# A change to a kernel

A Trainium2 kernel in raw Bass. Each change is traced through the code before it is run; then its result is given, and at the end why.

## The inputs

From the reference program:

~~~python
kernel_name = 'mk_lm_tower_d2_tok_ids1024_r4_ba9123'
~~~

The reference program's inputs, by name, type and shape:

~~~text
x: int32 [8, 256]
L0_tok_weights: float32 [1026, 256]
L0_attn_Wqkv: float32 [256, 768]
L0_attn_Wo: float32 [256, 256]
L0_attn_bo: float32 [256]
L0_ffn_w_router: float32 [256, 8]
L0_ffn_w1: float32 [8, 256, 1024]
L0_ffn_b1: float32 [8, 1024]
L0_ffn_w2: float32 [8, 1024, 256]
L0_ffn_b2: float32 [8, 256]
L1_attn_w_qkv: float32 [768, 256]
L1_attn_b_qkv: float32 [768]
L1_attn_w_out: float32 [256, 256]
L1_attn_b_out: float32 [256]
L1_ffn_w_freq_real: float32 [256, 256]
L1_ffn_w_freq_imag: float32 [256, 256]
L1_ffn_bias: float32 [256]
~~~

## The kernel

This version passes the check below. Parts that the changes do not touch are left out, as marked.

~~~python
import concourse.bass as bass
from concourse import mybir
from contextlib import ExitStack
fp32 = mybir.dt.float32
fp16 = mybir.dt.float16
i32 = mybir.dt.int32
u32 = mybir.dt.uint32
ALU = mybir.AluOpType
ACT = mybir.ActivationFunctionType
AX = mybir.AxisListType
P = 128
NB, T, D = 8, 256, 256
NT = NB * T // P
H, HD = 16, 16
NE, HID, TOPK = 8, 1024, 2
VW = HD + 1
TAB = 3
MT = (TOPK * NB * T + NE * (P - 1)) // P
CH = HID // P
WS = 64.0
EPS_LN, EPS_QK, EPS_L1 = 1e-5, 1e-6, 1e-6
KC = D // P
def wait(eng, sem, value):
    if isinstance(value, int) and value <= 0:
        return
    eng.wait_ge(sem, value)
def lm_tower(nc, x, table, wqkv0, wo0, bo0, wr, w1, b1, w2, b2, wqkv1, bqkv1, wout1, bout1,
# ... lines 28 to 30 left out
    with ctx:
        def sb(name, shape, dt):
            return ctx.enter_context(nc.sbuf_tensor(name, shape, dt))
        def sem(name):
            return ctx.enter_context(nc.semaphore(name))
# ... lines 36 to 39 left out
        WX = sb("expert_weights", [P, NE, 4, 2, 1024], fp16)
        h = sb("h", [P, NT, D], fp32)
        wA = sb("w_qkv_split", [P, KC, 2, 3 * D], fp16)
        wB = sb("w_o_split", [P, KC, 2, D], fp16)
        wM = sb("w_fft_split", [P, KC, 2, D], fp16)
        wR = sb("w_router_split", [P, KC, 2, NE], fp16)
        ident = sb("ident", [P, P], fp32)
        identh = sb("identh", [P, P], fp16)
# ... lines 48 to 50 left out
        bias_bc = sb("bias_bc", [P, 5 * D], fp32)
# ... lines 52 to 55 left out
        gate = sb("gate", [P, NT, 2], fp32)
        slot_i = sb("slot_i", [P, NT + 2, 2], i32)
        inv_i = sb("inv_i", [P, MT], i32)
        ej = sb("ej", [1, MT], i32)
        posy = sb("posy", [P, 2, 2, 1], i32)
        b1s = sb("b1s", [P, NE, CH], fp32)
        small = sb("small", [P, 64], fp32)
        mexp = sb("minus_half", [P, 32], fp32)
        epsc = sb("epsc", [P, 1], fp32)
        lg = sb("lg", [P, 2, NE], fp32)
        mx8 = sb("mx8", [P, 2, 8], fp32)
# ... lines 67 to 78 stand in the diff
            if len(shape) > 1:
                a = a.rearrange(f"p ({names}) -> p {names}", **{"abcdef"[i]: shape[i] for i in range(1, len(shape))})
            return a, at + words
        at = 0
        qkg, at = view(at, [2, 4, 2 * 4, HD])
        rp, at = view(at, [2, 2, 8, HD])
        rp2, at = view(at, [2, 8, HD])
        hl, at = view(at, [2, 2, 2, 4, 4, HD], fp16)
        qkT, at = view(at, [8, 2, T], fp16)
        vaug, at = view(at, [2, 2, H // 2, VW])
        E, at = view(at, [2, 2, 2 * T])
        o, at = view(at, [2, P])
        hnx, at = view(at, [D])
        osp, at = view(at, [2, 2, D], fp16)
        oTs, at = view(at, [2 * T])
        hn2 = arena[:, at - 4 * D - 2 * D:at - 4 * D].rearrange("p (a b) -> p a b", a=2)
# ... lines 95 to 118 stand in the diff
        u, at = view(at, [2 * D])
        usq, at = view(at, [2 * D])
        txT, at = view(at, [2, KC, P], fp16)
        ths, at = view(at, [2, D], fp16)
        tv, at = view(at, [H, VW])
        tokx_i, at = view(at, [T], i32)
        tokf, at = view(at, [T])
        jrow, at = view(at, [T])
        tm, at = view(at, [T])
        tsp, at = view(at, [T])
        tls, at = view(at, [T])
        tva, at = view(at, [T])
        thn, at = view(at, [D])
        wst2, at = view(at, [KC, D])
        wst3, at = view(at, [KC, NE])
        at = 0
        ltri, at = view(at, [P])
        tpre, at = view(at, [P])
        tsum, at = view(at, [NE])
        iota, at = view(at, [P + MT + NE + NT])
        iob, ioa, ioe, tokid = iota[:, 0:P], iota[:, P:P + MT], iota[:, P + MT:P + MT + NE], iota[:, P + MT + NE:]
        m0, at = view(at, [NT, NE])
        m1, at = view(at, [NT, NE])
        mc, at = view(at, [NT, NE])
        totb, at = view(at, [P])
        ohb, at = view(at, [2 * NT, P], fp16)
        oha, at = view(at, [2 * NT, MT], fp16)
        ra, at = view(at, [2 * NT])
        rb, at = view(at, [2 * NT])
        ri, at = view(at, [2 * NT], i32)
        ri2, at = view(at, [2 * NT], i32)
        ecmp, at = view(at, [MT, NE])
        e8, at = view(at, [8, NE])
        e8i, at = view(at, [NE], i32)
        pe8, at = view(at, [NT, NE])
        p1, at = view(at, [NT, NE])
        sf, at = view(at, [NT, 2])
        rq, at = view(at, [4 * NT])
        rqm, rqs, rqr = rq[:, 0:NT], rq[:, NT:2 * NT], rq[:, 2 * NT:3 * NT]
        onec, at = view(at, [1])
        rq_e, at = view(at, [MT])
        dft, at = view(at, [3, KC, D])
        fw, at = view(at, [2, KC, D])
        fa, at = view(at, [2, KC, D])
        assert at <= AW, at
        at = 0
        xs, at = view(at, [2, 2, D], fp16)
        exT, at = view(at, [2, 2, KC, P], fp16)
        g, at = view(at, [2, CH, P])
        gs, at = view(at, [2, 2, CH, P], fp16)
        y, at = view(at, [2, D])
        b2bc, at = view(at, [NE, D])
        mixr, at = view(at, [2, 1], i32)
        wst1, at = view(at, [KC, 3 * D])
        assert at <= AW, at
# ... lines 174 to 186 stand in the diff
        ld_w = sem("ld_w")
        ld_tab = sem("ld_tab")
        w_hi, w_lo = sem("w_hi"), sem("w_lo")
        pos_r, posT_r, posi_r = sem("pos_r"), sem("posT_r"), sem("posi_r")
        mexp_r, ones_r = sem("mexp_r"), sem("ones_r")
        t_var, t_pow, t_split, t_T, t_xT, t_mm = (sem(n) for n in ("t_var", "t_pow", "t_split", "t_T", "t_xT", "t_mm"))
        t_u, t_sum, t_rn, t_out, t_v, t_wr = (sem(n) for n in ("t_u", "t_sum", "t_rn", "t_out", "t_v", "t_wr"))
        g_qk = sem("g_qk")
# ... lines 195 to 202 left out
        ot_r, otc_r, wo_r = sem("ot_r"), sem("otc_r"), sem("wo_r")
        var_r, pw_r, hs_r = sem("var_r"), sem("pw_r"), sem("hs_r")
        xn_w = sem("xn_w")
        ht_r, htc_r, lgp_r, lgs_r = sem("ht_r"), sem("htc_r"), sem("lgp_r"), sem("lgs_r")
        h_r = sem("h_r")
        st_ld = [sem("st_ld0"), sem("st_ld1")]
        st_hi, st_free = sem("st_hi"), sem("st_free")
        dch, ach, pch = sem("dch"), sem("ach"), sem("pch")
# ... lines 211 to 221 stand in the diff
        m_x = [sem("m_x0"), sem("m_x1")]
        m_T, m_Tc, m_g1, m_act, m_gs, m_g2, m_y = (sem(n) for n in ("m_T", "m_Tc", "m_g1", "m_act", "m_gs", "m_g2", "m_y"))
        m_b2, m_hi = sem("m_b2"), sem("m_hi")
        m_yw = [sem("m_yw0"), sem("m_yw1")]
        out_w = sem("out_w")
# ... lines 227 to 235 stand in the diff
            for c in range(KC):
                for a, b in ((0, 0), (0, 1), (1, 0)):
                    m = nc.tensor.matmul(ps[:, out0:out0 + n1 - n0], xhl[:, a, c, :], w[:, c, b, n0:n1],
                                         start=(k == 0), stop=(k == last))
                    k += 1
            return m
# ... lines 242 to 246 left out
        def _(sp):
# ... lines 248 to 303 left out
            def y_out(j, i):
                sp.wait_ge(m_y, j + 3)
                sp.dma_start(table_view(y_d)[:, bass.ds(j, 1), :].rearrange("p t n -> p (t n)"), y[:, i, :]).then_inc(m_yw[i], 16)
            with sp.Fori(0, MT // 2) as jj:
# ... lines 308 to 321 stand in the diff
            def link(ins):
                ins.then_inc(pch, 1)
                done[0] = done[0] + 1
                pool.wait_ge(pch, done[0])
            nc.gpsimd.memset(tv[:, :, HD:VW], 1.0).then_inc(ones_r, 1)
            nc.gpsimd.memset(epsc[:], EPS_LN)
            nc.gpsimd.memset(mexp[:], -0.5).then_inc(mexp_r, 1)
# ... lines 329 to 368 left out
            def root(b):
# ... lines 370 to 372 left out
            def pool_body(b, first=False):
# ... lines 374 to 377 left out
                hb = h[:, bass.ds(b * 2, 2), :]
# ... lines 379 to 406 left out
            def token_rows(j, i):
                pool.wait_ge(m_T, j + 1)
                link(nc.gpsimd.tensor_copy(mixr[:, i, :], inv_i[:, bass.ds(j, 1)]))
                nc.gpsimd.indirect_dma_start(xs[:, i, :, :].rearrange("p a b -> p (a b)"), None, xn_d,
                                             bass.IndirectOffsetOnAxis(ap=mixr[:, i, :], axis=0)).then_inc(m_x[i], 16)
            with pool.Fori(0, MT // 2) as jj:
                pool.sem_clear(pch)
                done[0] = 0
                for i in range(2):
# ... lines 416 to 450 stand in the diff
            nc.scalar.activation(wA[:, :, 0, :], wst, ACT.Copy, scale=WS).then_inc(w_hi, 1)
            nc.scalar.activation(wB[:, :, 0, :], wst2, ACT.Copy, scale=WS).then_inc(w_hi, 1)
            nc.scalar.activation(wR[:, :, 0, :], wst3, ACT.Copy, scale=WS).then_inc(w_hi, 1)
            for t in range(TAB):
                act.wait_ge(t_mm, t + 1)
                wait(act, t_wr, 48 * t)
# ... lines 457 to 467 left out
            def rows_from(b, pg):
                act.wait_ge(tr_r, b * 4 + pg + 1)
                qk = qkT[:, 2 * pg:2 * pg + 2].rearrange("p a b t -> p (a b) t")
# ... lines 471 to 509 left out
            def gelu(j, i):
                e = act.value_load(ej[0:1, bass.ds(j, 1)], min_val=0, max_val=NE - 1)
                for q in range(2):
                    act.wait_ge(m_g1, j * 2 + q + 3)
                    act.wait_ge(m_gs, j * 2 + q + 1)
                    for c in range(4 * q, 4 * q + 4):
                        last = nc.scalar.activation(g[:, i, c, :], psS[:, 2 * i + q, (c % 4) * P:(c % 4 + 1) * P],
                                                    ACT.Gelu_apprx_tanh, bias=b1s[:, bass.ds(e, 1), c], scale=1.0 / WS)
                    last.then_inc(m_act, 1)
            with act.Fori(0, MT // 2) as jj:
# ... lines 520 to 529 stand in the diff
            def link(ins):
                ins.then_inc(dch, 1)
                done[0] = done[0] + 1
                dve.wait_ge(dch, done[0])
# ... lines 534 to 561 left out
            for t in range(TAB):
# ... lines 563 to 568 left out
                V.tensor_copy(txT.rearrange("p a b c -> p (a b) c"), psTh[0]).then_inc(t_xT, 1)
                dve.wait_ge(t_u, t + 1)
                link(V.tensor_tensor(usq, u, u, ALU.mult))
                wait(dve, t_rn, t)
                V.tensor_reduce(small[:, 32:64], usq.rearrange("p (a b) -> p a b", b=HD), AX.X, ALU.add).then_inc(t_sum, 1)
                dve.wait_ge(t_rn, t + 1)
                V.tensor_tensor(u.rearrange("p (a b) -> p a b", b=HD), u.rearrange("p (a b) -> p a b", b=HD),
# ... lines 576 to 588 stand in the diff
                dve.wait_ge(rope_r, b * 4 + pg + 1)
                wait(dve, tr_r, b * 4 + pg - 1)
                link(V.tensor_copy(zv[:, :, 0, :], y))
# ... lines 592 to 596 left out
            def head_outputs(b, gp):
                dve.wait_ge(oT_r, b * 2 + gp + 1)
                av = psW.rearrange("p (t h c) -> p t h c", t=2, c=32)
# ... lines 600 to 602 left out
                hi = osp[:, :, 0, gp * P:(gp + 1) * P]
# ... lines 604 to 608 left out
            def residual(b):
                hb = h[:, bass.ds(b * 2, 2), :]
# ... lines 611 to 639 left out
            def stage_low(b, q):
                dve.wait_ge(st_hi, b * 4 + q + 1)
                hi = WX[:, bass.ds(b, 1), q, 0, :].rearrange("p e n -> p (e n)")
                lo = WX[:, bass.ds(b, 1), q, 1, :].rearrange("p e n -> p (e n)")
# ... lines 644 to 771 left out
                dve.wait_ge(m_yw[1 - i], 16 * ((j - 1) // 2) + 16)
                y_in(j - 1, 1 - i)
            dve.wait_ge(m_yw[0], 16 * ((MT - 1) // 2) + 16)
            y_in(MT - 1, 0)
            dve.wait_ge(m_yw[0], 16 * ((MT + 1) // 2) + 16)
# ... lines 777 to 868 stand in the diff
            def transpose_rows(ps, rows):
                for a in range(2):
                    for c in range(KC):
                        last = TR(ps[:, a * KC + c, :], rows[:, a, c * P:(c + 1) * P], identh[:])
                return last
# ... lines 874 to 896 left out
            def scores(b, p):
                pe.wait_ge(qk_r, b * 4 + p // 2 + 1)
                wait(pe, ex_r, b * 8 + p - 1)
                for e in range(2):
                    rows = slice(64 * e, 64 * e + 64)
# ... lines 902 to 905 left out
            def weighted(b, p):
                gp = p // 4
# ... lines 908 to 911 left out
                for e in range(2):
                    hd = 2 * (p % 4) + e
# ... lines 914 to 1052 left out
            rows_T(MT - 1, 0, MT // 2)
            outputs(MT - 3, 0)
            hidden(MT - 1, 0)
            outputs(MT - 2, 1)
# ... lines 1057 to 1118 stand in the diff
def constants():
    import numpy as np
    f = np.float32
# ... lines 1122 to 1162 left out
~~~

## The check

Each version is built for the chip and then run in the instruction-level simulator with its race detector on. The run must end, and the outputs must be finite and agree with the reference within bounds. A version can fail by a data race, a semaphore race, a deadlock, NaN or inf, wrong values, a read of memory that it has not written, or a refusal by the build. The simulator fills memory that was never written with NaN and refuses most reads of bytes that still belong to an earlier tile.

## Change 1, to the kernel above

~~~diff
--- before.py
+++ after.py
@@ -67,12 +67,12 @@
         ix8 = sb("ix8", [P, 2, 8], u32)
         AW = 9536
         arena = sb("arena", [P, AW], fp32)
-        def view(at, shape, dt=fp32):
+        def view(at, shape, dt=fp32, memory=None):
             n = 1
             for s in shape:
                 n *= s
             words = n if dt in (fp32, i32, u32) else n // 2
-            a = arena[:, at:at + words]
+            a = (arena[:] if memory is None else memory)[:, at:at + words]
             if dt != fp32:
                 a = a.bitcast(dt)
             names = " ".join("abcdef"[i] for i in range(len(shape)))
@@ -95,24 +95,26 @@
         assert at <= AW, at
         xTa = bias_bc[:, 3 * D:5 * D].bitcast(fp16).rearrange("p (a b c d) -> p a b c d", a=2, b=2, c=KC)
         hsa = wM.rearrange("p a b c -> p a b c")
+        big = WX[:].rearrange("p a b c d -> p (a b c d)").bitcast(fp32)
+        def late(at, shape, dt=fp32):
+            return view(at, shape, dt, big)
         at = 0
-        lx, at = view(at, [2, 2 * D])
-        lr, at = view(at, [2 * D])
-        lhl, at = view(at, [2 * H, 4, HD], fp16)
-        lqkT, at = view(at, [8, 2, T], fp16)
-        lvaug, at = view(at, [2, H, VW])
-        lE, at = view(at, [2, 2, 2 * T])
-        lo, at = view(at, [2, D])
-        losp, at = view(at, [2, 2, D], fp16)
-        xT = [None, None]
-        hs = [None, None]
-        for i in range(2):
-            xT[i], at = view(at, [2, KC, P], fp16)
-            hs[i] = wM[:, i, :, :]
-        hn = lo[:, 0, :]
-        mask3, at = view(at, [3, P])
-        x1, _ = view(0, [3 * D])
-        assert at <= AW, at
+        lx, at = late(at, [2, 2 * D])
+        lmn, at = late(at, [2, 2 * D])
+        lr, at = late(at, [2, 2, H, HD])
+        lhl, at = late(at, [2, 2, 2, 4, 4, HD], fp16)
+        lqkT, at = late(at, [8, 2, T], fp16)
+        lv, at = late(at, [2, 2, H // 2, HD])
+        lvaug, at = late(at, [2, 2, H // 2, VW])
+        lE, at = late(at, [2, 2, 3, P])
+        lo, at = late(at, [2, P])
+        lhn, at = late(at, [2, D])
+        losp, at = late(at, [2, 2, D], fp16)
+        loTs, at = late(at, [2 * T])
+        lhs, at = late(at, [2, 2, D], fp16)
+        lxT, at = late(at, [2, 2, KC, P], fp16)
+        lyT, at = late(at, [2, 2, KC, P], fp16)
+        mask3, at = late(at, [3, P])
         at = 0
         wst, at = view(at, [KC, 3 * D])
         tb, at = view(at, [TAB, D])
@@ -174,13 +176,12 @@
         wst1o = stage[:, 0, 0:KC * D].rearrange("p (a b) -> p a b", a=KC)
         sflat = stage[:].rearrange("p a b -> p (a b)")
         yg = sflat[:, 0:4 * D].rearrange("p (a b c) -> p a b c", a=2, b=2)
-        hs1 = [sflat[:, 4 * D + D * i:4 * D + D * (i + 1)].bitcast(fp16).rearrange("p (a b) -> p a b", a=2) for i in range(2)]
-        mn = sflat[:, 6 * D:8 * D]
         psT = [ctx.enter_context(nc.psum_tensor(f"psT{i}", [P, 512], fp32)) for i in range(2)]
         psS = ctx.enter_context(nc.psum_tensor("psS", [P, 4, 512], fp32))
         psO = [ctx.enter_context(nc.psum_tensor(f"psO{i}", [P, 512], fp32)) for i in range(2)]
         psW = psT[1][:]
         psWh = psW.bitcast(fp16).rearrange("p (a b c) -> p a b c", a=2, b=4)
+        psTb = psT[0][:].bitcast(fp16).rearrange("p (a b c) -> p a b c", a=2, b=4)
         psTf = psT[0][:].bitcast(fp16).rearrange("p (s q t) -> p s q t", s=2, q=4)
         psTh = [t[:, 0:256].bitcast(fp16).rearrange("p (a b) -> p a b", a=4) for t in psT]
         ld_x, ld_ident, ld_small = sem("ld_x"), sem("ld_ident"), sem("ld_small")
@@ -211,11 +212,18 @@
         rt_a = sem("rt_a")
         w1_hi, w1_lo, w1_ld, l1_ld = sem("w1_hi"), sem("w1_lo"), sem("w1_ld"), sem("l1_ld")
         f_a, f_ac, f_m, f_mh, f_ml = (sem(n) for n in ("f_a", "f_ac", "f_m", "f_mh", "f_ml"))
-        n_y = [[sem(f"n_y{k}{i}") for i in range(2)] for k in range(2)]
-        (n_cmb, n_var, n_pow, n_hs, n_hT, n_hTc, n_qkv, n_x1, n_v, n_min, n_exp, n_r, n_spl, n_tr, n_qk, n_sc, n_ms, n_av,
-         n_no, n_osp, n_oT, n_oTc, n_wo, n_h3, n_var2, n_pow2, n_hs2, n_gT, n_gTc, n_ff, n_out, n_hb, n_fb) = (
-            sem("n_" + n) for n in ("cmb var pow hs hT hTc qkv x1 v min exp r spl tr qk sc ms av no osp oT oTc wo h3 "
-                                    "var2 pow2 hs2 gT gTc ff out hb fb").split())
+        n_y = sem("n_y")
+        n_var, n_pow = sem("n_var"), sem("n_pow")
+        n_hs, n_hT, n_hTc = sem("n_hs"), sem("n_hT"), sem("n_hTc")
+        n_qkv, n_x = sem("n_qkv"), sem("n_x")
+        n_min, n_exp, n_hl, n_spl = sem("n_min"), sem("n_exp"), sem("n_hl"), sem("n_spl")
+        n_tr, n_qk = sem("n_tr"), sem("n_qk")
+        n_sc, n_av = sem("n_sc"), sem("n_av")
+        n_ms, n_mid, n_pm = sem("n_ms"), sem("n_mid"), sem("n_pm")
+        n_vc, n_oc, n_oT, n_osp = sem("n_vc"), sem("n_oc"), sem("n_oT"), sem("n_osp")
+        n_lT, n_lTc, n_wo = sem("n_lT"), sem("n_lTc"), sem("n_wo")
+        n_var2, n_pow2, n_hs2, n_gT, n_gTc = sem("n_var2"), sem("n_pow2"), sem("n_hs2"), sem("n_gT"), sem("n_gTc")
+        n_ff, n_out, n_hb, n_fb = sem("n_ff"), sem("n_out"), sem("n_hb"), sem("n_fb")
         rt_ld, rt_d, rt_e, rt_c, rt_tot, rt_totc, rt_pre, rt_oh, rt_inv, rt_idx = (
             sem(n) for n in ("rt_ld", "rt_d", "rt_e", "rt_c", "rt_tot", "rt_totc", "rt_pre", "rt_oh", "rt_inv", "rt_idx"))
         m_w = [sem("m_w0"), sem("m_w1")]
@@ -227,9 +235,9 @@
         mv_t = small[:, 0:6].rearrange("p (a b) -> p a b", b=2)
         st_t = small[:, 8:26].rearrange("p (a b) -> p a b", b=6)
         bst = [small[:, 8:14], small[:, 14:20]]
+        mvq = small[:, 20:24].rearrange("p (a b) -> p a b", b=2)
         mvp = small[:, 0:4].rearrange("p (a b) -> p a b", b=2)
         rden2 = small[:, 32:48].rearrange("p (a b) -> p a b", a=2)
-        rden = small[:, 32:48].rearrange("p (a b) -> p a b", b=2)
         block = ctx.enter_context(nc.Block())
         def split3(ps, xhl, w, n0, n1, out0=0):
             k, last = 0, 3 * KC - 1
@@ -308,14 +316,14 @@
                 for i in range(2):
                     y_out(jj * 2 + i, i)
             y_out(MT - 1, 0)
+            sp.wait_ge(m_y, MT + 2)
             for k in (0, 2):
                 sp.dma_start(mask3[:, k, :], c_causal).then_inc(l1_ld, 16)
             with sp.Fori(0, NB) as b:
-                for half in range(2):
-                    sp.wait_ge(n_out, b * 2 + half + 1)
-                    sp.dma_start(out.rearrange("b (s p) d -> p (b s) d", p=P)[:, bass.ds(b * 2 + half, 1), :],
-                                 h[:, bass.ds(b * 2 + half, 1), :]).then_inc(out_w, 16)
-            sp.wait_ge(out_w, 16 * NT)
+                sp.wait_ge(n_out, b + 1)
+                sp.dma_start(out.rearrange("b (s p) d -> p (b s) d", p=P)[:, bass.ds(b * 2, 2), :],
+                             h[:, bass.ds(b * 2, 2), :]).then_inc(out_w, 16)
+            sp.wait_ge(out_w, 16 * NB)
         @block.gpsimd
         def _(pool):
             done = [0]
@@ -416,35 +424,64 @@
                     token_rows(jj * 2 + i, i)
             token_rows(MT - 1, 0)
             def slot_rows(b):
+                link(nc.gpsimd.tensor_copy(posy[:, :, :, 0], slot_i[:, bass.ds(b * 2, 2), :]))
                 for half in range(2):
                     for k in range(2):
-                        link(nc.gpsimd.tensor_copy(posy[:, k, half, :], slot_i[:, bass.ds(b * 2 + half, 1), k]))
                         nc.gpsimd.indirect_dma_start(yg[:, k, half, :], None, y_d, bass.IndirectOffsetOnAxis(
-                            ap=posy[:, k, half, :], axis=0)).then_inc(n_y[k][half], 16)
-            def inverse_root(half, count, raised):
-                pool.wait_ge(raised[0], count)
-                a = small[:, 4 * half + 2:4 * half + 3]
-                link(nc.gpsimd.tensor_tensor(a, small[:, 4 * half + 1:4 * half + 2], epsc[:], ALU.add))
-                nc.gpsimd.tensor_tensor(a, a, mexp[:, 0:1], ALU.pow).then_inc(raised[1], 1)
+                            ap=posy[:, half, k, :], axis=0)).then_inc(n_y, 16)
+            def inverse_root(b, stats, root, ready, done_sem):
+                pool.wait_ge(ready, b + 1)
+                link(nc.gpsimd.tensor_tensor(root, stats[:, :, 1], epsc[:].to_broadcast([P, 2]), ALU.add))
+                nc.gpsimd.tensor_tensor(root, root, mexp[:, 0:2], ALU.pow).then_inc(done_sem, 1)
+            def add_bias(b, bias, ready, done_sem):
+                pool.wait_ge(ready, b + 1)
+                hb = h[:, bass.ds(b * 2, 2), :]
+                nc.gpsimd.tensor_tensor(hb, hb, bias.unsqueeze(1).to_broadcast([P, 2, D]), ALU.add).then_inc(done_sem, 1)
+            def mask_second(b, p):
+                pool.wait_ge(n_mid, b * 8 + p + 1)
+                e = lE[:, p % 2, 1, 0:3:2, :]
+                nc.gpsimd.tensor_tensor(e, e, mask3[:, 0:3:2, :], ALU.mult).then_inc(n_pm, 1)
+            def next_rows(b):
+                inverse_root(b, mvp, small[:, 4:6], n_var, n_pow)
+            def pool_late(b, tail=True, prep=True, ahead=True, ahead2=True):
+                mask_second(b, 1)
+                if prep:
+                    add_bias(b + 1, bias_bc[:, 3 * D:4 * D], n_hs, n_hb)
+                mask_second(b, 2)
+                mask_second(b, 3)
+                if tail:
+                    inverse_root(b - 1, mvq, small[:, 24:26], n_var2, n_pow2)
+                mask_second(b, 4)
+                if tail:
+                    add_bias(b - 1, bias_bc[:, 4 * D:5 * D], n_hs2, n_fb)
+                for p in range(5, 8):
+                    mask_second(b, p)
+                if prep:
+                    mask_second(b + 1, 0)
+                if ahead:
+                    next_rows(b + 2)
+                if ahead2:
+                    slot_rows(b + 3)
             pool.wait_ge(m_yw[0], 16 * ((MT + 1) // 2) + 16)
             pool.wait_ge(m_yw[1], 16 * (MT // 2) + 16)
             pool.wait_ge(l1_ld, 80)
             slot_rows(0)
-            with pool.Fori(0, NB) as b:
+            next_rows(0)
+            slot_rows(1)
+            add_bias(0, bias_bc[:, 3 * D:4 * D], n_hs, n_hb)
+            next_rows(1)
+            slot_rows(2)
+            mask_second(0, 0)
+            pool_late(0, tail=False)
+            with pool.Fori(0, NB - 4) as bb:
                 pool.sem_clear(pch)
                 done[0] = 0
-                for half in range(2):
-                    inverse_root(half, b * 2 + half + 1, (n_var, n_pow))
-                for half in range(2):
-                    pool.wait_ge(n_hs, b * 2 + half + 1)
-                    ht = h[:, bass.ds(b * 2 + half, 1), :].rearrange("p a b -> p (a b)")
-                    nc.gpsimd.tensor_tensor(ht, ht, bias_bc[:, 3 * D:4 * D], ALU.add).then_inc(n_hb, 1)
-                slot_rows(b + 1)
-                for half in range(2):
-                    inverse_root(half, b * 2 + half + 1, (n_var2, n_pow2))
-            for k in range(2):
-                for half in range(2):
-                    pool.wait_ge(n_y[k][half], 16 * (NB + 1))
+                pool_late(bb + 1)
+            pool_late(NB - 3, ahead2=False)
+            pool_late(NB - 2, ahead=False, ahead2=False)
+            pool_late(NB - 1, prep=False, ahead=False, ahead2=False)
+            inverse_root(NB - 1, mvq, small[:, 24:26], n_var2, n_pow2)
+            add_bias(NB - 1, bias_bc[:, 4 * D:5 * D], n_hs2, n_fb)
         @block.scalar
         def _(act):
             act.wait_ge(ld_w, 48)
@@ -520,10 +557,66 @@
                 for i in range(2):
                     gelu(jj * 2 + i, i)
             gelu(MT - 1, 0)
-            with act.Fori(0, NB) as b:
-                for half in range(2):
-                    act.wait_ge(n_min, b * 2 + half + 1)
-                    nc.scalar.activation(mn, mn, ACT.Exp).then_inc(n_exp, 1)
+            def second_head(b, p):
+                act.wait_ge(n_sc, b * 8 + p + 1)
+                wait(act, n_av, b * 8 + p - 1)
+                nc.scalar.activation(lE[:, p % 2, 1].rearrange("p a b -> p (a b)"), psS[:, 2 * (p % 2) + 1, 0:3 * P], ACT.Copy).then_inc(n_mid, 1)
+            def late_exp(b, half):
+                act.wait_ge(n_min, b * 2 + half + 1)
+                nc.scalar.activation(lmn[:, half], lmn[:, half], ACT.Exp).then_inc(n_exp, 1)
+            def late_parts(b, pg):
+                z = lhl[:, pg % 2]
+                act.wait_ge(n_hl, b * 4 + pg + 1)
+                nc.scalar.activation(z[:, :, 0, :, 2:4, :].rearrange("p a c d e -> p a c (d e)"),
+                                     z[:, :, 0, :, 0:2, :].rearrange("p a c d e -> p a c (d e)"), ACT.Copy)
+                nc.scalar.activation(z[:, :, 1, :, 2, :], z[:, :, 1, :, 1, :], ACT.Copy)
+                nc.scalar.activation(z[:, :, 1, :, 3, :], z[:, :, 1, :, 0, :], ACT.Copy).then_inc(n_spl, 1)
+            def late_rows_from(b, pg):
+                act.wait_ge(n_tr, b * 4 + pg + 1)
+                qk = lqkT[:, 2 * pg:2 * pg + 2].rearrange("p a b t -> p (a b) t")
+                nc.scalar.activation(qk.rearrange("p q (s t) -> p s q t", s=2), psTf, ACT.Copy).then_inc(n_qk, 1)
+            def late_sums_out(b, gp):
+                act.wait_ge(n_av, b * 8 + 4 * gp + 4)
+                wait(act, n_oT, b * 2 + gp)
+                nc.scalar.activation(loTs, psO[gp][:], ACT.Copy).then_inc(n_oc, 1)
+            def values_in(b, gp):
+                act.wait_ge(n_x, b * 3 + 3)
+                wait(act, n_av, b * 8 - 4 + 4 * gp)
+                nc.scalar.activation(lvaug[:, gp, :, :, 0:HD], lv[:, :, gp], ACT.Copy).then_inc(n_vc, 1)
+            def act_late(b, tail=True, prep=True):
+                for p in range(8):
+                    if p == 0 and tail:
+                        late_sums_out(b - 1, 1)
+                    if p < 7:
+                        second_head(b, p + 1)
+                    if p == 0:
+                        values_in(b, 1)
+                    if p == 4:
+                        late_sums_out(b, 0)
+                    if prep:
+                        if p in (3, 4):
+                            late_exp(b + 1, p - 3)
+                        if p == 4:
+                            values_in(b + 1, 0)
+                        if p >= 5:
+                            late_parts(b + 1, p - 5)
+                            late_rows_from(b + 1, p - 5)
+                        if p == 7:
+                            second_head(b + 1, 0)
+                            late_parts(b + 1, 3)
+                            late_rows_from(b + 1, 3)
+            for half in range(2):
+                late_exp(0, half)
+            values_in(0, 0)
+            for pg in range(4):
+                late_parts(0, pg)
+                late_rows_from(0, pg)
+            second_head(0, 0)
+            act_late(0, tail=False)
+            with act.Fori(0, NB - 2) as bb:
+                act_late(bb + 1)
+            act_late(NB - 1, prep=False)
+            late_sums_out(NB - 1, 1)
         @block.vector
         def _(dve):
             done = [0]
@@ -576,13 +669,6 @@
                                 small[:, 32:64].unsqueeze(2).to_broadcast([P, 2 * H, HD]), ALU.mult).then_inc(t_out, 1)
             dve.wait_ge(t_wr, 48 * TAB)
             V.memset(small[:, 0:1], 0.0).then_inc(st_free, 2)
-            def split_row(ready):
-                rv = lr.rearrange("p (a b) -> p a b", b=HD)
-                link(V.tensor_copy(lhl[:, :, 0, :], rv))
-                link(V.tensor_tensor(lhl[:, :, 1, :], rv, lhl[:, :, 0, :], ALU.subtract))
-                V.tensor_copy(lhl[:, 0:H, 2:4, :], lhl[:, 0:H, 0:2, :])
-                V.tensor_copy(lhl[:, H:2 * H, 2, :], lhl[:, H:2 * H, 1, :])
-                V.tensor_copy(lhl[:, H:2 * H, 3, :], lhl[:, H:2 * H, 0, :]).then_inc(ready, 1)
             def split_group(b, pg):
                 y, z = rp[:, pg % 2].rearrange("p a b c -> p (a b) c"), hl[:, pg % 2]
                 zv = z.rearrange("p a b c d e -> p (a b c) d e")
@@ -777,92 +863,151 @@
             dve.wait_ge(m_yw[1], 16 * (MT // 2) + 16)
             dve.wait_ge(l1_ld, 80)
             V.memset(mask3[:, 1, :], 1.0)
-            link(V.memset(lvaug[:, :, :, HD:VW], 1.0))
+            link(V.memset(lvaug[:, :, :, :, HD:VW], 1.0))
+            for i in range(2):
+                V.memset(psO[i][:], 0.0)
+            def seq(b):
+                return h[:, bass.ds(b * 2, 2), :]
             def row(b, half):
                 return h[:, bass.ds(b * 2 + half, 1), :].rearrange("p a b -> p (a b)")
-            def normalised(b, half, powered, ready):
-                dve.wait_ge(powered, b * 2 + half + 1)
-                link(V.tensor_scalar(hn, row(b, half), small[:, 4 * half:4 * half + 1], small[:, 4 * half + 2:4 * half + 3],
-                                     ALU.subtract, ALU.mult))
-                link(V.tensor_copy(hs1[half][:, 0, :], hn))
-                V.tensor_tensor(hs1[half][:, 1, :], hn, hs1[half][:, 0, :], ALU.subtract).then_inc(ready, 1)
-                dve.wait_ge(ready, b * 2 + half + 1)
-            with dve.Fori(0, NB) as b:
+            def statistics(b, stats, ready):
+                for half in range(2):
+                    last = V.bn_stats(bst[half], row(b, half))
+                link(last)
+                for half in range(2):
+                    last = V.bn_aggr(stats[:, half, :], bst[half])
+                last.then_inc(ready, 1)
+            def combine(b):
+                dve.wait_ge(n_y, b * 64 + 64)
+                for k in range(2):
+                    for half in range(2):
+                        gt = gate[:, bass.ds(b * 2 + half, 1), :].rearrange("p a b -> p (a b)")
+                        last = V.scalar_tensor_tensor(row(b, half), yg[:, k, half, :], gt[:, k:k + 1], row(b, half), ALU.mult, ALU.add)
+                    link(last)
+                statistics(b, mvp, n_var)
+            def late_normalise(b, stats, root, powered, ready):
+                dve.wait_ge(powered, b + 1)
+                for half in range(2):
+                    last = V.tensor_scalar(lhn[:, half, :], row(b, half), stats[:, half, 0:1], small[:, root + half:root + half + 1],
+                                           ALU.subtract, ALU.mult)
+                link(last)
+                link(V.tensor_copy(lhs[:, :, 0, :], lhn))
+                V.tensor_tensor(lhs[:, :, 1, :], lhn, lhs[:, :, 0, :], ALU.subtract).then_inc(ready, 1)
+            def late_rows_back(b, ready, bank, dst, done_sem):
+                dve.wait_ge(ready, b + 1)
+                V.tensor_copy(dst.rearrange("p a b c d -> p (a b c d)"), bank.bitcast(fp16)).then_inc(done_sem, 1)
+            def q_and_k(b, half):
+                dve.wait_ge(n_qkv, b * 3 + half + 1)
+                V.scalar_tensor_tensor(lx[:, half], psT[0][:], 1.0 / WS, bias_bc[:, 0:2 * D], ALU.mult, ALU.add).then_inc(n_x, 1)
+                dve.wait_ge(n_x, b * 3 + half + 1)
+                V.tensor_scalar(lmn[:, half], lx[:, half], 0.0, None, ALU.min).then_inc(n_min, 1)
+            def values(b):
+                dve.wait_ge(n_qkv, b * 3 + 3)
+                wait(dve, n_vc, b * 2)
+                V.scalar_tensor_tensor(lv.rearrange("p s a b c -> p s (a b c)"), psT[0][:].rearrange("p (s n) -> p s n", s=2),
+                                       1.0 / WS, bias_bc[:, 2 * D:3 * D].unsqueeze(1).to_broadcast([P, 2, D]),
+                                       ALU.mult, ALU.add).then_inc(n_x, 1)
+            def elu1(b, half):
+                dve.wait_ge(n_exp, b * 2 + half + 1)
+                return V.scalar_tensor_tensor(lr[:, half].rearrange("p a b c -> p (a b c)"), lx[:, half], 0.0, lmn[:, half],
+                                              ALU.max, ALU.add)
+            def late_split(b, pg):
+                z = lhl[:, pg % 2].rearrange("p a b c d e -> p (a b) c d e")
+                y = lr[:, :, :, 4 * pg:4 * pg + 4, :].rearrange("p a b c e -> p (a b) c e")
+                wait(dve, n_tr, b * 4 + pg - 1)
+                link(V.tensor_copy(z[:, :, :, 0, :], y))
+                V.tensor_tensor(z[:, :, :, 1, :], y, z[:, :, :, 0, :], ALU.subtract).then_inc(n_hl, 1)
+            def first_head(b, p):
+                dve.wait_ge(n_sc, b * 8 + p + 1)
+                wait(dve, n_av, b * 8 + p - 1)
+                V.tensor_tensor(lE[:, p % 2, 0], psS[:, 2 * (p % 2), 0:3 * P].rearrange("p (a b) -> p a b", b=P),
+                                mask3, ALU.mult).then_inc(n_ms, 1)
+            def late_heads(b, gp):
+                dve.wait_ge(n_oT, b * 2 + gp + 1)
+                av = psW.rearrange("p (t h c) -> p t h c", t=2, c=32)
+                link(V.tensor_scalar(rden2, av[:, :, :, HD], EPS_L1, None, ALU.add))
+                link(V.reciprocal(rden2, rden2))
+                link(V.tensor_tensor(lo.rearrange("p t (h c) -> p t h c", c=HD), av[:, :, :, 0:HD],
+                                     rden2.unsqueeze(3).to_broadcast([P, 2, 8, HD]), ALU.mult))
+                hi = losp[:, :, 0, gp * P:(gp + 1) * P]
+                link(V.tensor_copy(hi, lo))
+                V.tensor_tensor(losp[:, :, 1, gp * P:(gp + 1) * P], lo, hi, ALU.subtract).then_inc(n_osp, 1)
+            def late_residual(b):
+                dve.wait_ge(n_wo, b + 1)
+                dve.wait_ge(n_hb, b + 1)
+                link(V.scalar_tensor_tensor(seq(b), psW.rearrange("p (a b) -> p a b", a=2), 1.0 / WS, seq(b), ALU.mult, ALU.add))
+                statistics(b, mvq, n_var2)
+            def result(b):
+                dve.wait_ge(n_ff, b + 1)
+                dve.wait_ge(n_fb, b + 1)
+                V.scalar_tensor_tensor(seq(b), psW.rearrange("p (a b) -> p a b", a=2), 1.0 / WS, seq(b), ALU.mult, ALU.add).then_inc(n_out, 1)
+            def dve_late(b, tail=True, prep=True, ahead=True):
+                first_head(b, 1)
+                if tail:
+                    late_heads(b - 1, 1)
+                if prep:
+                    late_normalise(b + 1, mvp, 4, n_pow, n_hs)
+                first_head(b, 2)
+                if tail:
+                    late_rows_back(b - 1, n_lT, psW, lyT, n_lTc)
+                if prep:
+                    late_rows_back(b + 1, n_hT, psT[0][:], lxT, n_hTc)
+                first_head(b, 3)
+                if tail:
+                    late_residual(b - 1)
+                if prep:
+                    q_and_k(b + 1, 0)
+                first_head(b, 4)
+                if prep:
+                    q_and_k(b + 1, 1)
+                if tail:
+                    late_normalise(b - 1, mvq, 24, n_pow2, n_hs2)
+                first_head(b, 5)
+                if prep:
+                    values(b + 1)
+                    elu1(b + 1, 0)
+                    link(elu1(b + 1, 1))
+                    late_split(b + 1, 0)
+                if tail:
+                    late_rows_back(b - 1, n_gT, psW, lyT, n_gTc)
+                first_head(b, 6)
+                if prep:
+                    late_split(b + 1, 1)
+                first_head(b, 7)
+                if tail:
+                    result(b - 1)
+                if ahead:
+                    combine(b + 2)
+                if prep:
+                    late_split(b + 1, 2)
+                    first_head(b + 1, 0)
+                    late_split(b + 1, 3)
+                late_heads(b, 0)
+            combine(0)
+            late_normalise(0, mvp, 4, n_pow, n_hs)
+            combine(1)
+            late_rows_back(0, n_hT, psT[0][:], lxT, n_hTc)
+            q_and_k(0, 0)
+            q_and_k(0, 1)
+            values(0)
+            elu1(0, 0)
+            link(elu1(0, 1))
+            for pg in range(4):
+                late_split(0, pg)
+            first_head(0, 0)
+            dve_late(0, tail=False)
+            with dve.Fori(0, NB - 3) as bb:
                 dve.sem_clear(dch)
                 done[0] = 0
-                for half in range(2):
-                    ht = row(b, half)
-                    gt = gate[:, bass.ds(b * 2 + half, 1), :].rearrange("p a b -> p (a b)")
-                    dve.wait_ge(n_y[0][half], b * 16 + 16)
-                    dve.wait_ge(n_y[1][half], b * 16 + 16)
-                    link(V.scalar_tensor_tensor(ht, yg[:, 0, half, :], gt[:, 0:1], ht, ALU.mult, ALU.add))
-                    link(V.scalar_tensor_tensor(ht, yg[:, 1, half, :], gt[:, 1:2], ht, ALU.mult, ALU.add))
-                    link(V.bn_stats(bst[half], ht))
-                    V.bn_aggr(small[:, 4 * half:4 * half + 2], bst[half]).then_inc(n_var, 1)
-                for half in range(2):
-                    normalised(b, half, n_pow, n_hs)
-                for half in range(2):
-                    dve.wait_ge(n_hT, b * 2 + half + 1)
-                    V.tensor_copy(xT[half].rearrange("p a b c -> p (a b) c"), psTh[half]).then_inc(n_hTc, 1)
-                for half in range(2):
-                    dve.wait_ge(n_qkv, b * 2 + half + 1)
-                    V.scalar_tensor_tensor(x1[:, 0:2 * D], psS[:, 2 * half, :], 1.0 / WS, bias_bc[:, 0:2 * D],
-                                           ALU.mult, ALU.add).then_inc(n_x1, 1)
-                    V.scalar_tensor_tensor(lvaug[:, half, :, 0:HD], psS[:, 2 * half + 1, 0:D].rearrange("p (a b) -> p a b", b=HD),
-                                           1.0 / WS, bias_bc[:, 2 * D:3 * D].rearrange("p (a b) -> p a b", b=HD),
-                                           ALU.mult, ALU.add).then_inc(n_v, 1)
-                    dve.wait_ge(n_x1, b * 2 + half + 1)
-                    V.tensor_scalar(mn, x1[:, 0:2 * D], 0.0, None, ALU.min).then_inc(n_min, 1)
-                    dve.wait_ge(n_exp, b * 2 + half + 1)
-                    link(V.scalar_tensor_tensor(lr, x1[:, 0:2 * D], 0.0, mn, ALU.max, ALU.add))
-                    split_row(n_spl)
-                    for pg in range(4):
-                        dve.wait_ge(n_tr, b * 8 + half * 4 + pg + 1)
-                        V.tensor_copy(lqkT[:, 2 * pg:2 * pg + 2, :, half * P:(half + 1) * P],
-                                      psTh[pg % 2].rearrange("p (a b) c -> p a b c", a=2)).then_inc(n_qk, 1)
-                for p in range(8):
-                    dve.wait_ge(n_sc, b * 8 + p + 1)
-                    if p >= 2:
-                        dve.wait_ge(n_av, b * 8 + p - 1)
-                    ev = lE[:, p % 2, :, 0:3 * P]
-                    for e in range(2):
-                        last = V.tensor_tensor(ev[:, e, :], psS[:, 2 * (p % 2) + e, 0:3 * P],
-                                               mask3[:].rearrange("p a b -> p (a b)"), ALU.mult)
-                    last.then_inc(n_ms, 1)
-                    if p in (4, 7):
-                        gp = 0 if p == 4 else 1
-                        dve.wait_ge(n_av, b * 8 + 4 * gp + 4)
-                        av = psO[gp][:, 0:8 * 2 * VW].rearrange("p (a b c) -> p a b c", a=8, b=2)
-                        ov = lo[:, :, gp * P:(gp + 1) * P].rearrange("p b (a c) -> p a b c", c=HD)
-                        link(V.tensor_scalar(rden, av[:, :, :, HD], EPS_L1, None, ALU.add))
-                        link(V.reciprocal(rden, rden))
-                        link(V.tensor_tensor(ov, av[:, :, :, 0:HD], rden.unsqueeze(3).to_broadcast([P, 8, 2, HD]), ALU.mult))
-                        og = lo[:, :, gp * P:(gp + 1) * P]
-                        link(V.tensor_copy(losp[:, :, 0, gp * P:(gp + 1) * P], og))
-                        V.tensor_tensor(losp[:, :, 1, gp * P:(gp + 1) * P], og, losp[:, :, 0, gp * P:(gp + 1) * P],
-                                        ALU.subtract).then_inc(n_osp, 1)
-                for half in range(2):
-                    dve.wait_ge(n_oT, b * 2 + half + 1)
-                    V.tensor_copy(xT[half].rearrange("p a b c -> p (a b) c"), psTh[half]).then_inc(n_oTc, 1)
-                for half in range(2):
-                    ht = row(b, half)
-                    dve.wait_ge(n_wo, b * 2 + half + 1)
-                    dve.wait_ge(n_hb, b * 2 + half + 1)
-                    link(V.scalar_tensor_tensor(ht, psT[half][:, 0:D], 1.0 / WS, ht, ALU.mult, ALU.add))
-                    link(V.bn_stats(bst[half], ht))
-                    V.bn_aggr(small[:, 4 * half:4 * half + 2], bst[half]).then_inc(n_var2, 1)
-                for half in range(2):
-                    normalised(b, half, n_pow2, n_hs2)
-                    V.tensor_tensor(row(b, half), row(b, half), bias_bc[:, 4 * D:5 * D], ALU.add).then_inc(n_fb, 1)
-                for half in range(2):
-                    dve.wait_ge(n_gT, b * 2 + half + 1)
-                    V.tensor_copy(xT[half].rearrange("p a b c -> p (a b) c"), psTh[half]).then_inc(n_gTc, 1)
-                for half in range(2):
-                    ht = row(b, half)
-                    dve.wait_ge(n_ff, b * 2 + half + 1)
-                    dve.wait_ge(n_fb, b * 2 + half + 1)
-                    V.scalar_tensor_tensor(ht, psT[half][:, 0:D], 1.0 / WS, ht, ALU.mult, ALU.add).then_inc(n_out, 1)
-                dve.wait_ge(n_out, b * 2 + 2)
+                dve_late(bb + 1)
+            dve_late(NB - 2, ahead=False)
+            dve_late(NB - 1, prep=False, ahead=False)
+            late_heads(NB - 1, 1)
+            late_rows_back(NB - 1, n_lT, psW, lyT, n_lTc)
+            late_residual(NB - 1)
+            late_normalise(NB - 1, mvq, 24, n_pow2, n_hs2)
+            late_rows_back(NB - 1, n_gT, psW, lyT, n_gTc)
+            result(NB - 1)
         @block.tensor
         def _(pe):
             M, TR = nc.tensor.matmul, nc.tensor.transpose
@@ -1057,62 +1202,122 @@
             outputs(MT - 1, 0)
             pe.wait_ge(m_y, MT + 2)
             pe.wait_ge(w1_lo, 2)
-            with pe.Fori(0, NB) as b:
-                for half in range(2):
-                    pe.wait_ge(n_hs, b * 2 + half + 1)
-                    transpose_rows(psTh[half], hs1[half]).then_inc(n_hT, 1)
-                for half in range(2):
-                    pe.wait_ge(n_hTc, b * 2 + half + 1)
-                    split3(psS[:, 2 * half, :], xT[half], wA, 0, 2 * D)
-                    split3(psS[:, 2 * half + 1, :], xT[half], wA, 2 * D, 3 * D).then_inc(n_qkv, 1)
-                for half in range(2):
-                    pe.wait_ge(n_spl, b * 2 + half + 1)
-                    for pg in range(4):
-                        if half or pg >= 2:
-                            pe.wait_ge(n_qk, b * 8 + half * 4 + pg - 1)
-                        for a in range(2):
-                            for qk in range(2):
-                                hd = qk * H + 4 * pg + 2 * a
-                                last = TR(psTh[pg % 2][:, 2 * a + qk, :],
-                                          lhl[:, hd:hd + 2, :, :].rearrange("p a b c -> p (a b c)"), identh[:])
-                        last.then_inc(n_tr, 1)
-                for p in range(9):
-                    if p < 8:
-                        pe.wait_ge(n_qk, b * 8 + 5 + p // 2)
-                        if p >= 2:
-                            pe.wait_ge(n_ms, b * 8 + p - 1)
-                        else:
-                            pe.wait_ge(n_v, b * 2 + 2)
-                        for e in range(2):
-                            rows = slice(64 * e, 64 * e + 64)
-                            ps = psS[:, 2 * (p % 2) + e, :]
-                            M(ps[:, 0:T], lqkT[rows, p, 1, 0:P], lqkT[rows, p, 0, :], start=True, stop=True)
-                            last = M(ps[:, T:T + P], lqkT[rows, p, 1, P:T], lqkT[rows, p, 0, P:T], start=True, stop=True)
-                        last.then_inc(n_sc, 1)
-                    if p:
-                        pp = p - 1
-                        pe.wait_ge(n_ms, b * 8 + pp + 1)
-                        for e in range(2):
-                            hd = 2 * (pp % 4) + e
-                            for tt in range(2):
-                                col = (hd * 2 + tt) * VW
-                                blocks = ((0, 0),) if tt == 0 else ((1, 0), (2, 1))
-                                for n, (bl, st) in enumerate(blocks):
-                                    last = M(psO[pp // 4][:, col:col + VW], lE[:, pp % 2, e, bl * P:(bl + 1) * P],
-                                             lvaug[:, st, 2 * pp + e, :], start=(n == 0), stop=(n == len(blocks) - 1))
-                        last.then_inc(n_av, 1)
-                pe.wait_ge(n_osp, b * 2 + 2)
-                for half in range(2):
-                    transpose_rows(psTh[half], losp[:, half, :, :]).then_inc(n_oT, 1)
-                for half in range(2):
-                    pe.wait_ge(n_oTc, b * 2 + half + 1)
-                    split3(psT[half], xT[half], wB, 0, D).then_inc(n_wo, 1)
-                for half in range(2):
-                    pe.wait_ge(n_hs2, b * 2 + half + 1)
-                    transpose_rows(psTh[half], hs1[half]).then_inc(n_gT, 1)
-                for half in range(2):
-                    pe.wait_ge(n_gTc, b * 2 + half + 1)
-                    split3(psT[half], xT[half], wM, 0, D).then_inc(n_ff, 1)
+            def late_norm_T(b):
+                pe.wait_ge(n_hs, b + 1)
+                wait(pe, n_qk, b * 4)
+                for half in range(2):
+                    last = transpose_rows(psTb[:, half], lhs[:, half, :, :])
+                last.then_inc(n_hT, 1)
+            def late_qkv(b, part):
+                if part == 0:
+                    pe.wait_ge(n_hTc, b + 1)
+                else:
+                    pe.wait_ge(n_x, b * 3 + part)
+                if part < 2:
+                    last = split3(psT[0], lxT[:, part], wA, 0, 2 * D)
+                else:
+                    for half in range(2):
+                        last = split3(psT[0], lxT[:, half], wA, 2 * D, 3 * D, half * D)
+                last.then_inc(n_qkv, 1)
+            def late_group_T(b, pg):
+                pe.wait_ge(n_spl, b * 4 + pg + 1)
+                wait(pe, n_qk, b * 4 + pg)
+                if pg == 0:
+                    pe.wait_ge(n_x, b * 3 + 3)
+                for half in range(2):
+                    for a in range(2):
+                        for qk in range(2):
+                            last = TR(psTf[:, half, 2 * a + qk, :],
+                                      lhl[:, pg % 2, half, qk, 2 * a:2 * a + 2].rearrange("p a b c -> p (a b c)"), identh[:])
+                last.then_inc(n_tr, 1)
+            def late_scores(b, p):
+                pe.wait_ge(n_qk, b * 4 + p // 2 + 1)
+                wait(pe, n_ms, b * 8 + p - 1)
+                wait(pe, n_mid, b * 8 + p - 1)
+                for e in range(2):
+                    rows = slice(64 * e, 64 * e + 64)
+                    ps = psS[:, 2 * (p % 2) + e, :]
+                    M(ps[:, 0:T], lqkT[rows, p, 1, 0:P], lqkT[rows, p, 0, :], start=True, stop=True)
+                    last = M(ps[:, T:T + P], lqkT[rows, p, 1, P:T], lqkT[rows, p, 0, P:T], start=True, stop=True)
+                last.then_inc(n_sc, 1)
+            def late_weighted(b, p):
+                gp = p // 4
+                pe.wait_ge(n_ms, b * 8 + p + 1)
+                pe.wait_ge(n_pm, b * 8 + p + 1)
+                if p % 4 == 0:
+                    pe.wait_ge(n_vc, b * 2 + gp + 1)
+                    wait(pe, n_oc, b * 2 + gp - 1)
+                for e in range(2):
+                    hd = 2 * (p % 4) + e
+                    rows, c0 = slice(32 * (hd % 4), 32 * (hd % 4) + VW), (hd // 4) * T
+                    M(psO[gp][rows, c0:c0 + T], lvaug[:, gp, 0, hd, :], lE[:, p % 2, e, 0:2, :].rearrange("p a b -> p (a b)"),
+                      start=True, stop=False)
+                    last = M(psO[gp][rows, c0 + P:c0 + T], lvaug[:, gp, 1, hd, :], lE[:, p % 2, e, 2, :], start=False, stop=True)
+                last.then_inc(n_av, 1)
+            def late_sums_T(b, gp):
+                pe.wait_ge(n_oc, b * 2 + gp + 1)
+                if gp:
+                    pe.wait_ge(n_osp, b * 2 + 1)
+                else:
+                    wait(pe, n_out, b)
+                for tt in range(2):
+                    for st in range(2):
+                        last = TR(psW[:, (2 * tt + st) * P:(2 * tt + st + 1) * P], loTs[:, st * T + tt * P:st * T + (tt + 1) * P], ident[:])
+                last.then_inc(n_oT, 1)
+            def late_T(b, ready, rows, value, done_sem):
+                pe.wait_ge(ready, value)
+                for half in range(2):
+                    last = transpose_rows(psWh[:, half], rows[:, half, :, :])
+                last.then_inc(done_sem, 1)
+            def late_product(b, ready, w, done_sem):
+                pe.wait_ge(ready, b + 1)
+                for half in range(2):
+                    last = split3(psW[:, half * D:], lyT[:, half], w, 0, D)
+                last.then_inc(done_sem, 1)
+            def pe_late(b, tail=True, prep=True):
+                for p in range(8):
+                    if p < 7:
+                        late_scores(b, p + 1)
+                    elif prep:
+                        late_scores(b + 1, 0)
+                    late_weighted(b, p)
+                    if tail:
+                        if p == 0:
+                            late_sums_T(b - 1, 1)
+                        if p == 1:
+                            late_T(b - 1, n_osp, losp, b * 2, n_lT)
+                        if p == 2:
+                            late_product(b - 1, n_lTc, wB, n_wo)
+                        if p == 4:
+                            late_T(b - 1, n_hs2, lhs, b, n_gT)
+                        if p == 5:
+                            late_product(b - 1, n_gTc, wM, n_ff)
+                    if prep:
+                        if p == 0:
+                            late_norm_T(b + 1)
+                        if p in (2, 3, 4):
+                            late_qkv(b + 1, p - 2)
+                        if p >= 5:
+                            late_group_T(b + 1, p - 5)
+                        if p == 7:
+                            late_group_T(b + 1, 3)
+                    if p == 7:
+                        late_sums_T(b, 0)
+            late_norm_T(0)
+            for part in range(3):
+                late_qkv(0, part)
+            for pg in range(4):
+                late_group_T(0, pg)
+            late_scores(0, 0)
+            pe_late(0, tail=False)
+            with pe.Fori(0, NB - 2) as bb:
+                pe_late(bb + 1)
+            pe_late(NB - 1, prep=False)
+            late_sums_T(NB - 1, 1)
+            late_T(NB - 1, n_osp, losp, NB * 2, n_lT)
+            late_product(NB - 1, n_lTc, wB, n_wo)
+            late_T(NB - 1, n_hs2, lhs, NB, n_gT)
+            late_product(NB - 1, n_gTc, wM, n_ff)
 _HOST = ["x", "L0_tok_weights", "L0_attn_Wqkv", "L0_attn_Wo", "L0_attn_bo", "L0_ffn_w_router", "L0_ffn_w1", "L0_ffn_b1",
          "L0_ffn_w2", "L0_ffn_b2", "L1_attn_w_qkv", "L1_attn_b_qkv", "L1_attn_w_out", "L1_attn_b_out",
          "L1_ffn_w_freq_real", "L1_ffn_w_freq_imag", "L1_ffn_bias"]
~~~

### Trace

1. Hunks in order.
- `view` gains `memory`.
- The layer-1 tiles move from `arena` to `big`, an fp32 view of `WX`.
- `hs1` and `mn` go; `psTb` is a view of `psT[0]`.
- The `n_*` semaphores are renamed, with one `n_y`; `mvq` = `small[20:24]`; `rden` goes.
- SP waits `m_y`, then stores `h` per sequence.
- Pool gets `slot_rows`, `inverse_root`, `add_bias`, `mask_second`, `pool_late`.
- ACT gets `second_head`, `late_parts`, `late_rows_from`, `late_sums_out`, `values_in`.
- DVE and PE get a layer 1 pipelined over sequences b-1, b and b+1.

2. Space. `WX` is 65536 fp16, so 32768 words. Ends: lx 1024, lmn 2048, lr 3072, lhl 4096, lqkT 6144, lv 6656, lvaug 7200, lE 8736, lo 8992, lhn 9504, losp 10016, loTs 10528, lhs 11040, lxT 11552, lyT 12064, mask3 12448. It fits. `at = 0` follows, so later `arena` views are unmoved. The 37 `n_*` semaphores become 35.

3. Can a late write hit `WX` while PE still reads expert weights? MT = 5112//128 = 39. The mask DMA follows `sp.wait_ge(m_y, MT + 2)` = 41, the value `y_out` uses for j = 38 (j + 3). DVE's first late writes, the memsets of `mask3` and `lvaug`, follow its waits on both `m_yw`, themselves after `m_y`. ACT first writes `lmn` after `n_min`, and Pool writes lE after `n_mid`. Closed. `l1_ld` keeps 80, since the two causal loads remain.

4. Small columns: mvp 0:4, its root 4:6, bst 8:20, mvq 20:24, its root 24:26, rden2 32:48: disjoint. `combine(1)` rewrites mvp after `late_normalise(0)` waited `n_pow` 1. Pool rewrites 4:6 only after `n_var` 2, which follows that normalise on DVE's FIFO queue.

5. Gathers. `slot_rows(0)` posts 4×16 = 64 and `combine(0)` waits 64. Could `slot_rows(1)` overwrite `yg` or `posy` early, or blur the count? It follows `next_rows(0)`, which waits `n_var` 1, raised after `combine(0)` has waited all 64 and read yg. Never two batches in flight. Middle: `pool_late(3)` waits `n_var` 6, then issues rows 6. Last: loop b = 1..4 issues rows 4..7; `combine` in DVE's loop b = 1..5 covers 3..7. Index order agrees: posy is [half, k], as is `slot_i[:, 2b:2b+2, :]`.

6. `psT[0]`. `late_norm_T(b)` waits `n_qk` 4b; qkv part 0 waits `n_hTc`; parts 1 and 2 wait `n_x` 3b+1 and 3b+2; group 0 waits `n_x` 3b+3; group pg waits `n_qk` 4b+pg. Each overwrite follows the read of the previous contents. The value product puts two groups in one bank, but the first is complete before the second's start clears bits; clearing leaves data. Closed.

7. `psT[1]` (psW). `late_sums_T(b,0)` waits `n_out` b, so `result(b-1)` has read; at b = 0 no layer-1 user exists. `late_sums_T(b,1)` waits `n_osp` 2b+1; `late_T` waits `n_osp` 2b+2; wB's product waits `n_lTc`; the next transposes wait `n_hs2`, behind `late_residual`; wM's product waits `n_gTc`. Closed.

8. `psS` and lE. `late_scores(b,p)` waits `n_ms` and `n_mid` 8b+p-1, so both readers of head pair p-2 are done. DVE reads bank 2(p%2), ACT the next one. lE writers wait `n_av` 8b+p-1, so weighted p-2 is done. Pool multiplies blocks 0 and 2 in SBUF after `n_mid`; block 1 is unmasked, matching the ones in `mask3[:, 1, :]`. PE waits both `n_ms` and `n_pm`.

9. `psO`. Heads write 17 partitions per quadrant, yet `loTs` copies 128. Are 17..31 of each quadrant unwritten or NaN? `V.memset(psO[i][:], 0.0)` fills them; it precedes on DVE the `n_ms` that PE waits. Head hd+4 reuses hd's quadrant at columns 256 on, and its start clears bits only after head hd is finished, harmless by the Trainium skill's PSUM page. The second matmul, start=False, adds on columns P..T whose bits the first set. Reuse: p = 0 waits `n_oc` 2b-1, p = 4 waits 2b. Those count the copies of gp 0 and gp 1 of b-1. Closed.

10. Layout after transposing: column (2·tt+st)·128 + 32·(hd%4) + c, with st = hd//4, equals tt, head 4·st+hd%4, c in `av`. Column HD is the denominator. lhl flattens to 2 heads × 64; q parts hi,lo,hi,lo and k parts hi,lo,lo,hi give all four products. psTf's (s, 2a+qk, t) matches the rearranged lqkT.

11. Other reuses. lhl slot: `late_split` waits `n_tr` 4b+pg-1, so group pg-2 is transposed. lqkT pair 6:8 is rewritten after `n_tr` of group 3, issued behind scores(b,7). lvaug gp 0 waits `n_av` 8b-4, gp 1 waits 8b. lv waits `n_vc` 2b. loTs waits `n_oT` 2b+gp. `lhs` serves b+1, then b-1: DVE waits `n_hT` before the second write and `n_gT` before the next sequence. `lyT` is rewritten after `n_wo`, then after `n_ff`. losp is rewritten after `n_lT`. All close.

12. Deadlock, middle trip b = 3. PE p0: scores1, weighted0, sums_T(2,1), norm_T(4). ACT copied sums (2,1) first, needing `n_av` 24 and `n_oT` 5, both earlier. DVE: first_head1, late_heads(2,1), normalise(4), whose `n_pow` 5 came from `pool_late(2)`. PE p2 makes `n_wo`; residual(2) raises `n_var2` 3; Pool answers after mask 3, before mask 4. DVE then normalises b-1 before first_head5; PE's gT transpose at p4 needs only this, plus first_head4 and mask 4 for weighted4. values_in(4,0) at ACT p4 needs `n_x` 15, produced by DVE after first_head5, whose scores5 PE already issued. parts0 follows second_head6; PE group 0 follows scores6. At p7 ACT does parts2, second_head(4,0), parts3; PE has scores(4,0) ahead of groups 2 and 3; DVE orders split2, first_head(4,0), split3. `combine(5)` needs rows from `pool_late(2)`. No cycle.

13. First and last trips. At b = 0 nonpositive integer waits are skipped; Pool issues slot_rows(2) before `pool_late(0)`, so `combine(2)` is served. ACT and PE run 0, 1..6, 7; DVE 0, 1..5, 6, 7; Pool 0, 1..4, 5, 6, 7. Epilogues wait `n_oc` 16, `n_osp` 16, `n_hs2` 8. SP waits `out_w` 128 for 8 stores. `pch` and `dch` are cleared only after their owner has waited for every link, and `done` continues from one body's count after the loop.

14. Same-engine reads after writes on DVE: combine links each k; statistics links bn_stats; q_and_k waits `n_x`; the second elu is linked in order after the first; late_heads links each step. Roots on Pool are linked. `h`: each bias add follows `n_hs` or `n_hs2`, and residual and result wait `n_hb` and `n_fb`. Pool touches SBUF only; DVE and ACT write PSUM only through the fp32 memset.

15. Forecast: no fault was found. The riskiest new access is the full-bank copy of `psO` into `loTs`, closed by the DVE memset and the `n_oc` waits. The remaining risk lies in the long cross-engine ordering and in parts left out, such as the staging reads under `yg`, whose guards the diff leaves in place. The version should pass.

Verdict before the run: it passes the check (chance of passing: 85 in 100).

### Result

The version passed the check.

## Why change 1 passed

A near version failed with a data race:

~~~text
PsumBankConflict: PSUM bank conflict (core 0): Activation READ(psS) and the earlier DVE READ(psS) both use PSUM bank 2, partitions 0-31, and nothing orders them: the earlier instruction is DVE instruction #784 and engine Activation is only synchronized with DVE instructions through #783.
Prior Instruction I-2220 : DVE TensorTensor wait:S[n_sc]>=1 out=[dt.float32@expert_weights_set+7200:[[32768, 128], [256, 2], [1, 128]]] in=[dt.float32@psS_set:[[2048, 128], [256, 2], [1, 128]], dt.float32@expert_weights_set+12064:[[32768, 128], [0, 2], [1, 128]]] op=AluOpType.mult 
[cut]
~~~

From that version to this one (the hunks that bear on the fault; 13 others are left out):

~~~diff
--- before.py
+++ after.py
@@ -436,12 +438,25 @@
                 hb = h[:, bass.ds(b * 2, 2), :]
                 nc.gpsimd.tensor_tensor(hb, hb, bias.unsqueeze(1).to_broadcast([P, 2, D]), ALU.add).then_inc(done_sem, 1)
+            def mask_second(b, p):
+                pool.wait_ge(n_mid, b * 8 + p + 1)
+                e = lE[:, p % 2, 1, 0:3:2, :]
+                nc.gpsimd.tensor_tensor(e, e, mask3[:, 0:3:2, :], ALU.mult).then_inc(n_pm, 1)
             def next_rows(b):
                 inverse_root(b, mvp, small[:, 4:6], n_var, n_pow)
             def pool_late(b, tail=True, prep=True, ahead=True, ahead2=True):
+                mask_second(b, 1)
                 if prep:
                     add_bias(b + 1, bias_bc[:, 3 * D:4 * D], n_hs, n_hb)
+                mask_second(b, 2)
+                mask_second(b, 3)
                 if tail:
                     inverse_root(b - 1, mvq, small[:, 24:26], n_var2, n_pow2)
+                mask_second(b, 4)
+                if tail:
                     add_bias(b - 1, bias_bc[:, 4 * D:5 * D], n_hs2, n_fb)
+                for p in range(5, 8):
+                    mask_second(b, p)
+                if prep:
+                    mask_second(b + 1, 0)
                 if ahead:
                     next_rows(b + 2)
@@ -542,8 +558,8 @@
                     gelu(jj * 2 + i, i)
             gelu(MT - 1, 0)
-            def middle(b, p):
+            def second_head(b, p):
                 act.wait_ge(n_sc, b * 8 + p + 1)
                 wait(act, n_av, b * 8 + p - 1)
-                nc.scalar.activation(lE[:, p % 2, :, 1, :], psS[:, 2 * (p % 2):2 * (p % 2) + 2, P:2 * P], ACT.Copy).then_inc(n_mid, 1)
+                nc.scalar.activation(lE[:, p % 2, 1].rearrange("p a b -> p (a b)"), psS[:, 2 * (p % 2) + 1, 0:3 * P], ACT.Copy).then_inc(n_mid, 1)
             def late_exp(b, half):
                 act.wait_ge(n_min, b * 2 + half + 1)
@@ -901,11 +918,9 @@
                 link(V.tensor_copy(z[:, :, :, 0, :], y))
                 V.tensor_tensor(z[:, :, :, 1, :], y, z[:, :, :, 0, :], ALU.subtract).then_inc(n_hl, 1)
-            def diagonals(b, p):
+            def first_head(b, p):
                 dve.wait_ge(n_sc, b * 8 + p + 1)
                 wait(dve, n_av, b * 8 + p - 1)
-                for e in range(2):
-                    ps = psS[:, 2 * (p % 2) + e, :].rearrange("p (a b) -> p a b", b=P)
-                    last = V.tensor_tensor(lE[:, p % 2, e, 0:3:2, :], ps[:, 0:3:2, :], tri.unsqueeze(1).to_broadcast([P, 2, P]), ALU.mult)
-                last.then_inc(n_ms, 1)
+                V.tensor_tensor(lE[:, p % 2, 0], psS[:, 2 * (p % 2), 0:3 * P].rearrange("p (a b) -> p a b", b=P),
+                                mask3, ALU.mult).then_inc(n_ms, 1)
             def late_heads(b, gp):
                 dve.wait_ge(n_oT, b * 2 + gp + 1)
@@ -1229,5 +1244,5 @@
                 gp = p // 4
                 pe.wait_ge(n_ms, b * 8 + p + 1)
-                pe.wait_ge(n_mid, b * 8 + p + 1)
+                pe.wait_ge(n_pm, b * 8 + p + 1)
                 if p % 4 == 0:
                     pe.wait_ge(n_vc, b * 2 + gp + 1)
~~~

The place most easily broken is the pair of evacuations of `psS`. After each `n_sc`, DVE and ACT both start, and neither waits for the other. In the passing version `first_head` reads only `psS[:, 2 * (p % 2), 0:3 * P]` and `second_head` only `psS[:, 2 * (p % 2) + 1, 0:3 * P]`. Each index of `psS` is one bank, so the engines never meet in one. `late_scores` refills the two banks after waiting on both `n_ms` and `n_mid`.

The near version split by column block instead. `diagonals` read blocks 0 and 2 of both heads, and `middle` read block 1 of both, so the columns were disjoint but the banks shared. The message names this pair: ACT's READ of `psS` against DVE TensorTensor I-2220, waiting `n_sc`>=1, input `[256, 2]`, output at word 7200, the start of `lE`. That is `diagonals(0, 0)`, head 0.

The PSUM skill page states the rule: two engines may not use the same bank and quadrant at once, reads against reads included. The message applies it. Head 1's outer blocks then need masking after ACT's plain copy. `mask_second` does it in SBUF, where Pool may work, and `late_weighted` waits on `n_pm` for it.

On a chip. No chip run of this version is shown, and a pass in the simulator leaves that open.

The trace in hindsight. The forecast was right. Step 8 decided it: "DVE reads bank 2(p%2), ACT the next one". It did not name the read-against-read conflict that this prevents, and step 15 ranked the `psO` copy as the riskiest access instead. Recounted: 39 expert tiles, 35 `n_*` semaphores, an end at word 12448, `n_x` 15, and `n_oc` and `n_osp` 16 all hold. The pass settles, for the simulator, step 12's finding of no cycle and step 9's doubt about unwritten partitions. Step 15 left the staging reads under `yg` to unprinted lines.

To carry over. When two engines split the evacuation of a PSUM tile without ordering each other, check that the split is by bank (or 32-partition quadrant), since disjoint columns of one bank still conflict even when both only read.
